# Earlier start-up: paced input loads, statistics interleaved with weight scaling, first x transposes ahead of the group-norm sums

A Trainium2 kernel in raw Bass, reviewed for correctness before it was run.

## The reference

~~~python
import numpy as np
import jax
import jax.numpy as jnp
def _softmax(x, axis=-1):
    return jax.nn.softmax(x, axis=axis)
def _gelu(x):
    return jax.nn.gelu(x, approximate=True)
def _silu(x):
    return jax.nn.silu(x)
def _sigmoid(x):
    return jax.nn.sigmoid(x)
def _layernorm(x, axis=-1, eps=1e-05):
    m = jnp.mean(x, axis=axis, keepdims=True)
    v = jnp.var(x, axis=axis, keepdims=True)
    return (x - m) / jnp.sqrt(v + eps)
def _scatter_add(tgt, idx, src, axis=0):
    return tgt.at[idx].add(src)
def _segment_sum(src, seg, n):
    return jax.ops.segment_sum(src, seg, n)
kernel_name = 'mk_conv_preact_d1_conv_nhwc384_r2_e948ff'
def setup_inputs(seed: int=0):
    np.random.seed(seed)
    _w = jnp.asarray
    def _rec_inputs():
        import jax
        import jax.numpy as jnp
        _gk = jax.random.key(seed)
        x = -9.26e-05 + 0.9999 * jax.random.normal(jax.random.fold_in(_gk, 1), (1, 128, 192, 192), jnp.float32)
        return x
    x = _rec_inputs()
    def _L0_conv_setup():
        import jax, jax.numpy as jnp
        import numpy as np
        N_HEAD = 12
        SCALING = 0.17677669529663687
        key = jax.random.key(seed)
        ks = jax.random.split(key, 6)
        B, R, C, E = (1, 128, 192, 192)
        s = 1.0 / np.sqrt(E)
        return {'x': jax.random.normal(ks[0], (B, R, C, E), dtype=jnp.float32), 'Wq': jax.random.normal(ks[1], (E, E), dtype=jnp.float32) * s, 'Wk': jax.random.normal(ks[2], (E, E), dtype=jnp.float32) * s, 'Wv': jax.random.normal(ks[3], (E, E), dtype=jnp.float32) * s, 'Wq_s': jax.random.normal(ks[4], (E, E), dtype=jnp.float32) * s, 'Wk_s': jax.random.normal(ks[5], (E, E), dtype=jnp.float32) * s, 'res_mask': jnp.ones((B, C), dtype=jnp.int32), 'seq_mask': jnp.ones((B, R), dtype=jnp.int32)}
    _L0_conv_all = _L0_conv_setup()
    _L0_conv_in = {k: v for k, v in _L0_conv_all.items() if k in ('Wq', 'Wk', 'Wv', 'Wq_s', 'Wk_s', 'res_mask', 'seq_mask')}
    del _L0_conv_all
    return {'x': x, 'L0_conv_Wq': _L0_conv_in['Wq'], 'L0_conv_Wk': _L0_conv_in['Wk'], 'L0_conv_Wv': _L0_conv_in['Wv'], 'L0_conv_Wq_s': _L0_conv_in['Wq_s'], 'L0_conv_Wk_s': _L0_conv_in['Wk_s'], 'L0_conv_res_mask': _L0_conv_in['res_mask'], 'L0_conv_seq_mask': _L0_conv_in['seq_mask']}
def reference(x, L0_conv_Wq, L0_conv_Wk, L0_conv_Wv, L0_conv_Wq_s, L0_conv_Wk_s, L0_conv_res_mask, L0_conv_seq_mask):
    import jax
    import jax.numpy as jnp
    def _L0_conv_ref(x, Wq, Wk, Wv, Wq_s, Wk_s, res_mask, seq_mask):
        import jax, jax.numpy as jnp
        import numpy as np
        N_HEAD = 12
        SCALING = 0.17677669529663687
        B, R, C, E = x.shape
        H = N_HEAD
        D = E // H
        NEG = jnp.finfo(x.dtype).min
        scale_s = 1.0 / np.sqrt(D)
        msa = jnp.transpose(x, (0, 2, 1, 3))
        q0 = msa[:, :, 0]
        Qs = (q0 @ Wq_s).reshape(B, C, 1, H, D)
        Qs = jnp.transpose(Qs, (0, 1, 3, 2, 4)) * scale_s
        Ks = (msa @ Wk_s).reshape(B, C, R, H, D)
        Ks = jnp.transpose(Ks, (0, 1, 3, 4, 2))
        QKs = Qs @ Ks
        QKs = jnp.where(seq_mask[:, None, None, None, :] == 0, NEG, QKs)
        sw = jax.nn.softmax(QKs, axis=-1)
        sw = jnp.transpose(sw, (0, 4, 1, 2, 3))
        scaling = SCALING / np.sqrt(C)
        Q = (x @ Wq).reshape(B, R, C, H, D) * scaling * sw
        K = (x @ Wk).reshape(B, R, C, H, D)
        V = (x @ Wv).reshape(B, R, C, H, D)
        QK = jnp.einsum('brihd,brjhd->bhij', Q, K)
        rm = res_mask[:, :, None] * res_mask[:, None, :]
        QK = jnp.where(rm[:, None, :, :] == 0, NEG, QK)
        attn = jax.nn.softmax(QK, axis=-1)
        out = jnp.einsum('bhij,brjhd->brihd', attn, V)
        return out.reshape(B, R, C, E)
    def _gn(v, G=32, eps=1e-05):
        B_, H_, W_, C_ = v.shape
        g = v.reshape(B_, H_, W_, G, C_ // G)
        m = jnp.mean(g, axis=(1, 2, 4), keepdims=True)
        s = jnp.var(g, axis=(1, 2, 4), keepdims=True)
        return ((g - m) / jnp.sqrt(s + eps)).reshape(v.shape)
    def _ln_c(v, eps=1e-06):
        m = jnp.mean(v, axis=-1, keepdims=True)
        s = jnp.var(v, axis=-1, keepdims=True)
        return (v - m) / jnp.sqrt(s + eps)
    def _ln_t(v, eps=1e-05):
        m = jnp.mean(v, axis=-1, keepdims=True)
        s = jnp.var(v, axis=-1, keepdims=True)
        return (v - m) / jnp.sqrt(s + eps)
    def _to_tokens(v):
        B_, H_, W_, C_ = v.shape
        return v.reshape(B_, H_ * W_, C_)
    def _from_tokens(t, like):
        return t.reshape(like.shape)
    x = x + _L0_conv_ref(_gn(x), L0_conv_Wq, L0_conv_Wk, L0_conv_Wv, L0_conv_Wq_s, L0_conv_Wk_s, L0_conv_res_mask, L0_conv_seq_mask)
    return x
_drawn_inputs = setup_inputs
def setup_inputs(seed=0):
    import zlib
    import numpy as np
    out = dict(_drawn_inputs(seed))
    spreads = {}
    factors = {'L0_conv_Wq': 8.0, 'L0_conv_Wk': 8.0, 'L0_conv_Wq_s': 8.0, 'L0_conv_Wk_s': 8.0}
    for name, (base, spread) in spreads.items():
        noise = np.random.default_rng([zlib.crc32(name.encode()), seed]).standard_normal(out[name].shape)
        drawn = base * np.exp(spread * noise) if base else spread * noise
        out[name] = jnp.asarray(drawn.astype(out[name].dtype))
    for name, factor in factors.items():
        out[name] = (out[name] * factor).astype(out[name].dtype)
    return out
~~~

## The kernel before

This version passed the check below.

Parts that the change does not touch are left out, as marked.

~~~python
import concourse.bass as bass
from concourse import mybir
from contextlib import ExitStack
fp32 = mybir.dt.float32
fp16 = mybir.dt.float16
int32 = mybir.dt.int32
ALU = mybir.AluOpType
ACT = mybir.ActivationFunctionType
AX = mybir.AxisListType
R, C, E, H = 128, 192, 192, 12
D = E // H
G, GC = 32, E // 32
P = 128
E1 = E - P
HALF = H // 2
EH = HALF * D
FMAX = 3.4028234663852886e38
EPS = 1e-5
U_SCALE = 0.125
SW_SCALE = 2.0
CI = 8
SI = (2, 4)
NXT = (2, 4)
CW = (2 * EH + E, 2 * EH)
RI = 16
NRC = R // RI
NV = 5
NCH = C // CI
XC = 32
NXC = C // XC
WQ, WK, WV, WQS, WKS = range(5)
def row_column_attention(nc, x, wq, wk, wv, wqs, wks, res_mask, seq_mask, out):
    xs = x.rearrange("b r c e -> (b r) c e")
    outs = out.rearrange("b r c e -> (b r) c e")
    xt_dram = nc.dram_tensor("xt_scratch", [NCH // 2, P, 6 * CI * R], fp16, kind="Internal").ap()
    v0_dram = nc.dram_tensor("v0_scratch", [P, R, 2 * E], fp16, kind="Internal").ap()
    v1_dram = nc.dram_tensor("v1_scratch", [2, E1, R, E], fp16, kind="Internal").ap()
    ctx = ExitStack()
    with ctx:
        def sb(name, shape, dt=fp32):
            return ctx.enter_context(nc.sbuf_tensor(name, shape, dt))
        def sem(name):
            return ctx.enter_context(nc.semaphore(name))
        BIG = sb("BIG", [P, C * E])
        X = BIG[:, :]
        AR = C * E // 2
        QA = BIG[:, 0:AR].bitcast(fp16).rearrange("p (m s) -> p m s", s=2 * C)
        KA = BIG[:, AR:2 * AR].bitcast(fp16).rearrange("p (m s) -> p m s", s=2 * C)
        TT = [BIG[:, c * CI * E:(c + 1) * CI * E].bitcast(fp16).rearrange("p (s t n) -> p t s n", t=3, s=2)
              for c in range(NCH)]
        VN = 3 * RI * E // 2
# ... lines 52 to 55 left out
        XO = [BIG[:, AR + 2 * k * RI * E:AR + 2 * (k + 1) * RI * E].rearrange("p (t r e) -> p t r e", t=2, e=E)
              for k in range(3)]
        EXTRA = sb("EXTRA", [P, 10496])
# ... lines 59 to 64 left out
        XN = [part(CI * E).rearrange("p (t n) -> p t n", t=3) for _ in range(3)]
        place[0] = after_u
        ST = part(G * NXC * 6).rearrange("p (g c s) -> p g c s", g=G, c=NXC)
        X0 = part(2 * E).rearrange("p (t n) -> p t n", t=2)
        AB = part(2 * 256).rearrange("p (t n) -> p t n", t=2)
        row_i = part(C).bitcast(int32)
        DM = part(G * 2 * NXC).rearrange("p (g k) -> p g k", g=G)
        place[0] = after_u + 3 * CI * E
        WKT = part(2 * 256).rearrange("p (t n) -> p t n", t=2)
        QM = part(4 * C).rearrange("p (t a n) -> p t a n", t=2, a=2)
        place[0] = 0
        XT = [part(3 * CI * R // 2).bitcast(fp16) for _ in range(4)]
        VS = [q.rearrange("p (i s) -> p i s", s=2 * E) for q in XT[2:4]]
        at_first = place[0]
        FLAT = part(C * H)
        at_tq = place[0]
        TQ = [part(4 * EH) for _ in range(4)]
        TQ = [[q[:, 0:SI[h] * EH].rearrange("p (m i) -> p m i", i=SI[h]) for q in TQ] for h in range(2)]
        AT = [EXTRA[:, o:o + HALF * 2 * C].bitcast(fp16).rearrange("p (h t n) -> p h t n", h=HALF, t=2)
              for o in (at_first, 0)]
        place[0] = at_tq
        LG = [part(2 * 256).rearrange("p (t n) -> p t n", t=2) for _ in range(2)]
        LLOW = [part(C) for _ in range(2)]
        V0 = V0 + [EXTRA[:, HALF * 2 * C:HALF * 2 * C + RI * E].bitcast(fp16)
                   .rearrange("p (r s e) -> p r s e", s=2, e=E)]
        OLOW = [EXTRA[:, at_tq + k * 512:at_tq + (k + 1) * 512] for k in range(3)]
        SW = sb("SW", [P, C * H])
        V1 = V1 + [SW[:, 0:RI * E // 2].bitcast(fp16).rearrange("p (r e) -> p r e", e=E)]
        W = SW[:, 0:5 * 2 * E].rearrange("p (w t n) -> p w t n", w=5, t=2)
        QX = SW[:, 5 * 2 * E:6 * 2 * E].rearrange("p (t n) -> p t n", t=2)
        WP = sb("WP", [P, 2, 2, sum(CW)], fp16)
        ident = sb("ident", [P, P])
        ones = sb("ones", [P, P])
        M01 = sb("M01", [P, 2, C])
        NEG = sb("NEG", [P, 2, C])
# ... lines 100 to 107 left out
        res01 = col(2)
        parity = col(2)
        mx5, m5t, mxb, rv5, d5 = col(5), col(1), col(5), col(5), col(5)
        alpha = col(1)
        s1, mean, s2, s3, var, y, t_n, y2 = (col(G) for _ in range(8))
        abc = col(6)
        smx, ssum, sinv = col(18), col(18), col(18)
        lmx, lsum, linv = col(2), col(2), col(2)
        row01 = M01[:, 1, :]
        PS = ctx.enter_context(nc.psum_tensor("PS", [P, 8, 512], fp32))
        s_x = [sem(f"x_loaded{c}") for c in range(NXC)]
        s_params = sem("params_loaded")
        STORES = 16 * 7
        N_PARAMS = 5 * 3 + 2 + 4
        s_zero = sem("tiles_zeroed")
        s_const = sem("constants_ready")
        s_dve = sem("vector_step")
        s_wmax = sem("weight_max_ready")
        s_wmaxT = sem("weight_max_transposed")
        s_wd = sem("weight_max_diagonal")
        s_wb = sem("weight_max_everywhere")
        s_rv = sem("weight_scales_ready")
        s_wsc = sem("weights_scaled")
        s_wh = sem("weight_highs_ready")
        s_wl = sem("weight_lows_ready")
        s_wkt = sem("wks_and_x0_transposed")
        s_st1 = sem("row_means_summed")
        s_mm1 = sem("means_added")
        s_st2 = sem("squares_summed")
        s_mm2 = sem("squares_added")
        s_var = sem("variance_ready")
        s_std = sem("deviation_ready")
        s_ab = sem("scale_shift_rows")
        s_abT = sem("scale_shift_columns_psum")
        s_x0n = sem("x0_normalised")
        s_qs = sem("row_queries_psum")
        s_qm = sem("row_queries_masked")
        s_u = sem("score_vectors_psum")
        s_uh = sem("score_vector_highs")
        s_ul = sem("score_vectors_split")
        s_tr = sem("x_transposed")
        s_xn = sem("xnT_ready")
        s_h = sem("xnT_highs")
        s_l = sem("xnT_lows")
        s_sp = sem("xnT_stored")
        s_xc = sem("xnT_odd_tile_ready")
        s_ld = sem("xnT_even_tile_lows")
        s_sc = sem("scores_psum")
# ... lines 156 to 185 left out
        s_out = [sem(f"out_stored{k}") for k in range(3)]
        def when(eng, s, value):
            if not isinstance(value, int) or value > 0:
                eng.wait_ge(s, value)
        NG = [C // n for n in SI]
        SPT = [NXT[h] * CI // SI[h] for h in range(2)]
        TURNS = [NCH // n for n in NXT]
# ... lines 193 to 195 left out
        REGIONS = [[(0, P // (n * CI), C + E1), (P // (n * CI), TURNS[h], E1)] for h, n in enumerate(NXT)]
# ... lines 197 to 203 left out
                dh = dst_h[rows].rearrange("p (i s) -> p i s", s=n)[:, :, off:off + 2]
                dl = dst_l[rows].rearrange("p (i s) -> p i s", s=n)[:, :, off:off + 2]
                if high:
                    ins = eng.activation(dh, s, ACT.Copy, scale=U_SCALE)
                else:
                    ins = eng.scalar_tensor_tensor(dl, s, U_SCALE, dh, ALU.mult, ALU.subtract)
            return ins
        W_PARTS = ((0, WQ, 0, EH), (EH, WK, 0, EH), (2 * EH, WV, 0, E),
                   (CW[0], WQ, EH, EH), (CW[0] + EH, WK, EH, EH))
        U_AT = [1, 2, 3, 4, 5, 6]
        scored_at, scored = {c: [] for c in range(NCH)}, 0
        for c in range(U_AT[-1] + 1, NCH):
            if 2 * scored + 2 <= c - 3:
                scored_at[c].append(scored)
                scored += 1
        scored_at[NCH] = list(range(scored, NCH // 2))
        PARTS = 3
        BLOCKS = C * H // P // PARTS
        PAIRS = NCH // 2 // PARTS
        def part_psum(p):
            return PS[:, 2 * p:2 * p + 2, :].rearrange("p a b -> p (a b)")[:, 0:BLOCKS * P]
        BUF = [4, 0, 1, 2, 3]
        BPC = H
        block = ctx.enter_context(nc.Block())
        @block.sync
        def _(sp):
            for c in range(NXC):
                if c == 1:
                    sp.wait_ge(s_params, 16 * N_PARAMS)
                sp.dma_start(X[:, c * XC * E:(c + 1) * XC * E],
                             xs[:, c * XC:(c + 1) * XC, :].rearrange("r c e -> r (c e)")).then_inc(s_x[c], 16)
            for c in range(0, NCH, 2):
                sp.wait_ge(s_l, c + 2)
                sp.wait_ge(s_ld, c + 2)
                full = xt_dram[c // 2, :, 0:4 * CI * R].rearrange("p (c a n) -> p c a n", a=2, n=512)
                rest = xt_dram[c // 2, :, 4 * CI * R:6 * CI * R].rearrange("p (c a n) -> p c a n", a=2, n=512)
                src = BIG[:, c * CI * E:(c + 2) * CI * E].bitcast(fp16)
                src = src.rearrange("p (c t n) -> p c t n", t=3, n=512)
# ... lines 242 to 245 left out
                for s in range(2):
                    to = rest[s * E1:(s + 1) * E1]
                    sp.dma_start(to[:, :, 0, :], mixed[0:E1, s::2, :]).then_inc(s_sp, 16)
                    sp.dma_start(to[:, :, 1, :], odd[E1:P, s::2, :]).then_inc(s_sp, 16)
            sp.wait_ge(s_sc, NCH // 2)
            sp.wait_ge(s_sp, STORES * NCH // 2)
            def load_xt(h, pair, odd, b):
                src = xt_dram[bass.ds(pair, 1), :, :].rearrange("a p n -> p (a n)")
# ... lines 254 to 272 left out
            for b in range(2):
                load_xt(0, 0, b, b)
            for t0, t1, second in ((1, 9, False), (9, TURNS[0], True)):
                with sp.Fori(t0, t1) as t:
                    for b in range(2):
                        first(t, b, second)
            for b in range(2):
                sp.wait_ge(s_kvl[0], (NCH - 1 + b) * (CI // SI[0]))
                store_v(NCH - 2 + b, b, True)
            for b in range(4):
                if b == 2:
                    for k in range(2):
                        sp.wait_ge(s_vs[k], 32 * (NCH // 2))
                load_xt(1, b // 2, b % 2, b)
            with sp.Fori(1, TURNS[1]) as t:
# ... lines 288 to 332 left out
        def _(pool):
            pool.memset(ident[:, :], 0.0).then_inc(s_zero, 1)
            pool.memset(ones[:, :], 1.0).then_inc(s_const, 1)
            pool.memset(UH1.bitcast(fp32), 0.0).then_inc(s_const, 1)
            pool.memset(UL1.bitcast(fp32), 0.0).then_inc(s_const, 1)
            pool.memset(res_i[:, :], 1).then_inc(s_zero, 1)
            pool.wait_ge(s_zero, 2)
            pool.affine_select(out=ident[:, :], in_=ident[:, :], compare_op=ALU.not_equal, fill=1.0,
                               base=0, pattern=[[-1, P]], channel_multiplier=1).then_inc(s_const, 1)
            pool.wait_ge(s_wh, 1)
            for col0, w, w0, n in W_PARTS:
                pool.tensor_tensor(WP[:, 1, :, col0:col0 + n], W[:, w, :, w0:w0 + n],
                                   WP[:, 0, :, col0:col0 + n], ALU.subtract).then_inc(s_wl, 1)
            for c in range(NCH):
                pool.wait_ge(s_h, c + 1)
                pool.tensor_tensor(TT[c][:, 1:3, 1, :], XN[c % 3][:, 1:3, :], TT[c][:, 1:3, 0, :],
# ... lines 349 to 359 left out
                for hp in range(HALF):
                    m = n * HALF + hp
                    pool.wait_ge(s_ol, m + 1)
                    pool.wait_ge(s_ad, 2 * m + 2)
                    o = XO[n % 3][0:E1, 1, :, hp * 2 * D:(hp + 1) * 2 * D]
                    pool.tensor_tensor(o, o, OLOW[m % 3][0:E1, :].rearrange("p (r e) -> p r e", r=RI),
                                       ALU.add).then_inc(s_lo, 1)
        @block.scalar
        def _(act):
            act.wait_ge(s_zero, 2)
            for k, w in enumerate((wq, wk, wv, wqs, wks)):
                act.dma_start(W[:, k, 0, :], w[0:P, :]).then_inc(s_params, 16)
                act.dma_start(W[0:E1, k, 1, :], w[P:E, :]).then_inc(s_params, 16)
                act.dma_start(W[E1:P, k, 1, :], w[P:E, :]).then_inc(s_params, 16)
            act.dma_start(X0[:, 0, :], xs[0, 0:P, :]).then_inc(s_params, 16)
            act.dma_start(X0[0:E1, 1, :], xs[0, P:C, :]).then_inc(s_params, 16)
            act.dma_start(seq_i[:, :], seq_mask.rearrange("a r -> r a")).then_inc(s_params, 16)
            act.dma_start(res_i[:, 0:1], res_mask[:, 0:P].rearrange("a r -> r a")).then_inc(s_params, 16)
            act.dma_start(res_i[0:E1, 1:2], res_mask[:, P:C].rearrange("a r -> r a")).then_inc(s_params, 16)
            act.dma_start(row_i, res_mask.partition_broadcast(P).rearrange("p a r -> p (a r)")
                          ).then_inc(s_params, 16)
            act.wait_ge(s_rv, 1)
            for k in range(5):
                ins = nc.scalar.mul(W[:, k, :, :], W[:, k, :, :], rv5[:, k:k + 1])
            ins.then_inc(s_wsc, 1)
            act.wait_ge(s_wsc, 1)
            for col0, w, w0, n in W_PARTS:
                ins = nc.scalar.copy(WP[:, 0, :, col0:col0 + n], W[:, w, :, w0:w0 + n])
            ins.then_inc(s_wh, 1)
            act.wait_ge(s_var, 1)
            nc.scalar.activation(t_n, var, ACT.Sqrt).then_inc(s_std, 1)
            def xn_high(c):
                act.wait_ge(s_xn, c + 1)
                act.wait_ge(s_xc, c + 1)
                nc.scalar.copy(TT[c][:, :, 0, :], XN[c % 3]).then_inc(s_h, 1)
            act.wait_ge(s_const, 4)
            act.wait_ge(s_x0n, 1)
            for c in range(NCH):
                act.wait_ge(s_tr, c + 1)
                when(act, s_l, c - 2)
                when(act, s_ld, c - 2)
                nc.scalar.activation(XN[c % 3][:, 2, :], PS[:, 3 * (c % 2) + 2, :], ACT.Identity,
                                     bias=abc[:, 5:6], scale=abc[:, 2:3]).then_inc(s_xc, 1)
                if c:
                    xn_high(c - 1)
                if c in U_AT:
                    k = U_AT.index(c)
                    act.wait_ge(s_u, k + 1)
                    u_out(nc.scalar, PS[:, 6:8, :], k, True).then_inc(s_uh, 1)
            xn_high(NCH - 1)
            for p in range(PARTS):
                act.wait_ge(s_ssh, p + 1)
# ... lines 412 to 416 left out
            for h in range(2):
# ... lines 418 to 420 left out
                def body(t):
                    for g in range(SPT[h]):
                        n = SPT[h] * t + g
                        ps = projected(h, g)
                        b, at = divmod(g * SI[h], CI)
                        act.wait_ge(s_pj[h], n + 1)
                        if h == 0:
                            if at == 0:
                                when(act, s_vs[b], 32 * t)
                            nc.scalar.copy(VS[b][:, at:at + SI[h], 0:E],
                                           ps[:, :, 2 * EH:2 * EH + E]).then_inc(s_kvh[h], 1)
                        nc.scalar.copy(KA[:, :, bass.ds(SI[h] * n, SI[h])],
# ... lines 433 to 444 left out
                for k in range(HALF):
                    act.wait_ge(s_qk[h], k + 1)
                    when(act, s_lr[h], k - 1)
                    nc.scalar.copy(LLOW[k % 2][0:E1, :], PS[E1:P, 2 * (k % 2) + 1, 0:C]).then_inc(s_ll[h], 1)
                    act.wait_ge(s_ls[h], k + 1)
# ... lines 450 to 453 left out
            for m in range(NRC * HALF):
                act.wait_ge(s_av, 2 * m + 2)
                when(act, s_lo, m - 2)
                nc.scalar.activation(OLOW[m % 3][0:E1, :], PS[E1:P, (2 * m + 1) % 8, :], ACT.Copy,
                                     scale=mxb[0:E1, WV:WV + 1]).then_inc(s_ol, 1)
        @block.vector
        def _(dve):
            v = nc.vector
            count = [0]
            def step(ins):
                count[0] += 1
                ins.then_inc(s_dve, 1)
                dve.wait_ge(s_dve, count[0])
            def statistics(c):
                dve.wait_ge(s_x[c], 16)
                xv = X[:, c * XC * E:(c + 1) * XC * E].rearrange("p (i e) -> p i e", e=E)
                for g in range(G):
                    ins = v.bn_stats(ST[:, g, c, :], xv[:, :, g * GC:(g + 1) * GC])
                return ins
            statistics(0)
            dve.wait_ge(s_const, 4)
            dve.wait_ge(s_params, 16 * N_PARAMS)
            v.tensor_scalar(res01, res_i[:, :], 0, None, ALU.not_equal)
            v.tensor_scalar(seq01, seq_i[:, :], 0, None, ALU.not_equal)
            step(v.tensor_scalar(row01, row_i, 0, None, ALU.not_equal))
            v.tensor_scalar(M01[:, 0, :], row01, res01[:, 0:1], None, ALU.mult)
            step(v.tensor_scalar(seqneg, seq01, -1.0, FMAX, ALU.add, ALU.mult))
            step(v.tensor_scalar(M01[:, 1, :], row01, res01[:, 1:2], None, ALU.mult))
            v.tensor_scalar(NEG[:, :, :], M01[:, :, :], -1.0, FMAX, ALU.add, ALU.mult)
            v.tensor_reduce(parity, ident[:, :].rearrange("p (g a s) -> p a g s", a=2, s=D), AX.XY, ALU.add)
            v.tensor_reduce(mx5, W.rearrange("p w t n -> p w (t n)"), AX.X, ALU.max,
                            apply_absolute_value=True).then_inc(s_wmax, 1)
            dve.wait_ge(s_wmaxT, 1)
            step(v.tensor_reduce(m5t[0:5, :], PS[0:5, 0, 0:P], AX.X, ALU.max))
            v.tensor_scalar(d5[0:5, :], ident[0:5, 0:5], m5t[0:5, :], None, ALU.mult).then_inc(s_wd, 1)
            dve.wait_ge(s_wb, 1)
            step(v.tensor_scalar(mxb, PS[:, 1, 0:5], 1e-30, None, ALU.max))
            v.reciprocal(rv5, mxb).then_inc(s_rv, 1)
            step(v.tensor_tensor(alpha, mxb[:, WQ:WQ + 1], mxb[:, WK:WK + 1], ALU.mult))
            step(v.tensor_scalar(alpha, alpha, 0.17677669529663687 / C ** 0.5 / SW_SCALE, None, ALU.mult))
            step(v.tensor_tensor(seqscale, mxb[:, WQS:WQS + 1], mxb[:, WKS:WKS + 1], ALU.mult))
            step(v.tensor_scalar(seqscale, seqscale, seq01, 1.0 / D ** 0.5 / U_SCALE, ALU.mult, ALU.mult))
            dve.wait_ge(s_wkt, 1)
            v.tensor_copy(WKT[:, 0, :], PS[:, 2, 0:256])
            step(v.tensor_copy(WKT[0:E1, 1, :], PS[0:E1, 2, 256:512]))
            for c in range(1, NXC):
                ins = statistics(c)
            step(ins)
            sv = ST.rearrange("p g c (a s) -> p g (c a) s", s=3)
            K = 2 * NXC
            n_sub = XC * GC // 2
            v.tensor_reduce(s1, sv[:, :, :, 1], AX.X, ALU.add).then_inc(s_st1, 1)
            step(v.tensor_reduce(s3, sv[:, :, :, 2], AX.X, ALU.add))
            dve.wait_ge(s_mm1, 1)
            step(v.tensor_scalar(mean, PS[:, 1, 0:G], 1.0 / (K * R), None, ALU.mult))
            step(v.tensor_tensor(DM, sv[:, :, :, 1], mean.unsqueeze(2).to_broadcast([P, G, K]), ALU.subtract))
            step(v.tensor_tensor(DM, DM, DM, ALU.mult))
            step(v.tensor_reduce(s2, DM, AX.X, ALU.add))
            v.scalar_tensor_tensor(s2, s2, float(n_sub), s3, ALU.mult, ALU.add).then_inc(s_st2, 1)
            dve.wait_ge(s_mm2, 1)
            v.tensor_scalar(var, PS[:, 0, 0:G], 1.0 / (n_sub * K * R), EPS, ALU.mult,
                            ALU.add).then_inc(s_var, 1)
            dve.wait_ge(s_std, 1)
            step(v.reciprocal(y, t_n))
            step(v.tensor_tensor(t_n, y, y, ALU.mult))
            step(v.tensor_tensor(t_n, t_n, var, ALU.mult))
            step(v.tensor_scalar(t_n, t_n, -0.5, 1.5, ALU.mult, ALU.add))
            step(v.tensor_tensor(y, y, t_n, ALU.mult))
            step(v.scalar_tensor_tensor(y2, mean, -1.0, y, ALU.mult, ALU.mult))
            for k, q in enumerate((y, y2)):
                step(v.tensor_copy(AB[:, k, 0:E].rearrange("p (g s) -> p g s", s=GC),
                                   q.unsqueeze(2).to_broadcast([P, G, GC])))
            v.tensor_copy(AB[:, :, E:256], AB[:, :, 0:E1]).then_inc(s_ab, 1)
            dve.wait_ge(s_abT, 1)
            step(v.tensor_copy(abc, PS[:, 7, 0:6]))
            v.tensor_scalar(QX[:, 0, :], PS[:, 6, 0:C], abc[:, 0:1], abc[:, 3:4], ALU.mult, ALU.add)
            v.tensor_scalar(QX[0:E1, 1, :], PS[0:E1, 6, C:2 * C], abc[0:E1, 1:2], abc[0:E1, 4:5],
                            ALU.mult, ALU.add).then_inc(s_x0n, 1)
            dve.wait_ge(s_qs, 1)
            for a in range(2):
                v.tensor_scalar(QM[:, 0, a, :], PS[:, 7, 0:C], parity[:, a:a + 1], None, ALU.mult)
            for a in range(2):
                ins = v.tensor_scalar(QM[0:E1, 1, a, :], PS[0:E1, 7, C:2 * C], parity[0:E1, a:a + 1], None,
                                      ALU.mult)
            ins.then_inc(s_qm, 1)
            def score(m):
                if m == 0:
                    dve.wait_ge(s_wl, len(W_PARTS))
                dve.wait_ge(s_sc, m + 1)
                v.tensor_scalar(SW[:, 2 * m * CI * H:2 * (m + 1) * CI * H], PS[:, 6 + m % 2, 0:2 * CI * H],
                                seqscale, seqneg, ALU.mult, ALU.add).then_inc(s_se, 1)
            def low(c):
                dve.wait_ge(s_h, c + 1)
                v.tensor_tensor(TT[c][:, 0, 1, :], XN[c % 3][:, 0, :], TT[c][:, 0, 0, :],
                                ALU.subtract).then_inc(s_ld, 1)
            for c in range(NCH):
                dve.wait_ge(s_tr, c + 1)
                when(dve, s_l, c - 2)
                when(dve, s_ld, c - 2)
                for k in range(2):
                    ins = v.tensor_scalar(XN[c % 3][:, k, :], PS[:, 3 * (c % 2) + k, :], abc[:, k:k + 1],
                                          abc[:, 3 + k:4 + k], ALU.mult, ALU.add)
                ins.then_inc(s_xn, 1)
                if c >= 2:
                    low(c - 2)
                if c in U_AT:
                    k = U_AT.index(c)
                    dve.wait_ge(s_uh, k + 1)
                    u_out(v, PS[:, 6:8, :], k, False).then_inc(s_ul, 1)
                for k in scored_at.get(c - 1, []):
                    score(k)
            low(NCH - 2)
            for m in scored_at[NCH - 1]:
                score(m)
            low(NCH - 1)
            def part(p):
                cols = slice(p * BLOCKS, (p + 1) * BLOCKS)
                return (FLAT.rearrange("p (k r) -> p k r", r=R)[:, cols, :], smx[:, cols], ssum[:, cols],
                        sinv[:, cols])
            for p in range(PARTS):
# ... lines 574 to 576 left out
                step(v.tensor_reduce(top, st, AX.X, ALU.max))
                dve.wait_ge(s_l, NCH if p == PARTS - 1 else NCH - 1)
                v.tensor_tensor(flat, st, top.unsqueeze(2).to_broadcast([P, BLOCKS, R]),
                                ALU.subtract).then_inc(s_ssh, 1)
                if p < len(scored_at[NCH]):
                    score(scored_at[NCH][p])
            for p in range(PARTS):
                flat, _, total, inv = part(p)
                dve.wait_ge(s_sex, p + 1)
                step(v.tensor_reduce(total, flat, AX.X, ALU.add))
                step(v.reciprocal(inv, total))
                step(v.tensor_scalar(inv, inv, SW_SCALE, None, ALU.mult))
                v.tensor_tensor(flat, flat, inv.unsqueeze(2).to_broadcast([P, BLOCKS, R]),
                                ALU.mult).then_inc(s_snm, 1)
            dve.wait_ge(s_sw, 1)
            for h in range(2):
                def body(t):
                    for g in range(SPT[h]):
                        n = SPT[h] * t + g
                        si = SI[h]
                        ps = projected(h, g)
                        b, at = divmod(g * si, CI)
                        dve.wait_ge(s_kvh[h], (2 - h) * (n + 1))
                        when(dve, s_ql[h], n - 3)
                        swv = SW[:, bass.ds(si * n * H, si * H)].rearrange("p (i m) -> p m i", m=H)
                        swv = swv[:, h * HALF:(h + 1) * HALF, :]
# ... lines 603 to 606 left out
                        if h == 0:
                            vs = VS[b][:, at:at + si, :]
                            v.tensor_tensor(vs[:, :, E:2 * E], ps[:, :, 2 * EH:2 * EH + E], vs[:, :, 0:E],
                                            ALU.subtract)
# ... lines 611 to 656 left out
            for m in range(NRC * BPC):
# ... lines 658 to 663 left out
                v.scalar_tensor_tensor(o, PS[0:rows, m % 8, :].rearrange("p (r e) -> p r e", r=RI),
                                       mxb[0:rows, WV:WV + 1], o, ALU.mult, ALU.add).then_inc(s_ad, 1)
        @block.tensor
        def _(pe):
            mm = nc.tensor.matmul
            pe.wait_ge(s_const, 4)
            pe.wait_ge(s_wmax, 1)
            nc.tensor.transpose(PS[0:5, 0, 0:P], mx5, ident[:, :]).then_inc(s_wmaxT, 1)
            pe.wait_ge(s_wd, 1)
            mm(PS[:, 1, 0:5], ones[0:5, :], d5[0:5, :], start=True, stop=True).then_inc(s_wb, 1)
            pe.wait_ge(s_wsc, 1)
            nc.tensor.transpose(PS[:, 2, 0:P], W[:, WKS, 0, 0:P], ident[:, :])
            nc.tensor.transpose(PS[:, 2, P:E], W[0:E1, WKS, 1, 0:P], ident[0:E1, 0:E1])
            nc.tensor.transpose(PS[:, 2, E:256], W[0:E1, WKS, 0, 0:P], ident[0:E1, 0:E1])
            nc.tensor.transpose(PS[0:E1, 2, 256:384], W[:, WKS, 0, P:E], ident[:, :])
            nc.tensor.transpose(PS[0:E1, 2, 384:448], W[0:E1, WKS, 1, P:E], ident[0:E1, 0:E1])
            nc.tensor.transpose(PS[0:E1, 2, 448:512], W[0:E1, WKS, 0, P:E], ident[0:E1, 0:E1])
            nc.tensor.transpose(PS[:, 6, 0:P], X0[:, 0, 0:P], ident[:, :])
            nc.tensor.transpose(PS[:, 6, P:C], X0[0:E1, 1, 0:P], ident[0:E1, 0:E1])
            nc.tensor.transpose(PS[0:E1, 6, C:C + P], X0[:, 0, P:E], ident[:, :])
            nc.tensor.transpose(PS[0:E1, 6, C + P:2 * C], X0[0:E1, 1, P:E], ident[0:E1, 0:E1]).then_inc(s_wkt, 1)
            pe.wait_ge(s_st1, 1)
            mm(PS[:, 1, 0:G], ones[:, :], s1, start=True, stop=True).then_inc(s_mm1, 1)
            pe.wait_ge(s_st2, 1)
            mm(PS[:, 0, 0:G], ones[:, :], s2, start=True, stop=True).then_inc(s_mm2, 1)
            pe.wait_ge(s_ab, 1)
            for k in range(2):
                for t, e0 in enumerate((0, P, E1)):
                    ins = mm(PS[:, 7, 3 * k + t:3 * k + t + 1], AB[0:1, k, e0:e0 + P],
                             ones[0:1, 0:1], start=True, stop=True)
            ins.then_inc(s_abT, 1)
            def row_queries():
                pe.wait_ge(s_x0n, 1)
                for m, (lo, n) in enumerate(((0, P), (P, E1))):
                    po = PS[0:n, 7, m * C:(m + 1) * C]
                    mm(po, W[:, WQS, 0, lo:lo + n], QX[:, 0, :], start=True, stop=False)
                    ins = mm(po, W[0:E1, WQS, 1, lo:lo + n], QX[0:E1, 1, :], start=False, stop=True)
                ins.then_inc(s_qs, 1)
            def score_vectors(k):
                pe.wait_ge(s_qm, 1)
                when(pe, s_ul, k)
                for hd in (2 * k, 2 * k + 1):
                    t, row, par = hd // 8, 32 * ((hd % 8) // 2), hd % 2
                    for o, n, e0, cols in ((0, C // 2, 0, QM[row:row + 32, t, par, 0:C:2]),
                                           (C // 2, C // 2, E1, QM[row:row + 32, t, par, 1:C:2]),
                                           (C, C, P, QM[row:row + 32, t, par, :])):
                        ins = mm(PS[:, 6 + par, o:o + n], WKT[row:row + 32, t, e0:e0 + P], cols,
                                 start=True, stop=True)
                ins.then_inc(s_u, 1)
            def scores(m):
                pe.wait_ge(s_l, 2 * m + 2)
                pe.wait_ge(s_ld, 2 * m + 2)
                pe.wait_ge(s_ul, len(U_AT))
                when(pe, s_se, m - 1)
                first = True
                for q in range(CI):
                    j = m * CI + q
                    tt, q2 = TT[2 * m + q // (CI // 2)], q % (CI // 2)
                    for a in range(2):
                        for s, u in ((0, UH0), (0, UL0), (1, UH0)):
                            mm(PS[:, 6 + m % 2, (2 * q + a) * H:(2 * q + a + 1) * H],
                               tt[:, 2 * a, s, q2 * P:(q2 + 1) * P],
                               u[:, (a * C // 2 + j) * H:(a * C // 2 + j + 1) * H],
                               start=first, stop=False, skip_group_check=True)
                            first = False
                    for s, u in ((0, UH1), (0, UL1), (1, UH1)):
                        ins = mm(PS[:, 6 + m % 2, 2 * q * H:(2 * q + 2) * H], tt[:, 1, s, q2 * P:(q2 + 1) * P],
                                 u[:, j * 2 * H:(j + 1) * 2 * H], start=False, stop=True,
                                 skip_group_check=True)
                ins.then_inc(s_sc, 1)
            for c in range(NCH):
                b = c % 2
                when(pe, s_xn, c - 1)
                when(pe, s_xc, c - 1)
                for q in range(CI // 2):
                    for k in range(3):
                        at = (c * CI + 2 * q) * E + k * P
                        ins = nc.tensor.transpose(PS[:, 3 * b + k, q * P:(q + 1) * P], X[:, at:at + P],
                                                  ident[:, :])
                ins.then_inc(s_tr, 1)
                if c == 0:
                    row_queries()
                if c in U_AT:
                    score_vectors(U_AT.index(c))
                for k in scored_at[c]:
                    scores(k)
            def part_transposes(p, src):
                for k in range(BLOCKS):
                    ins = nc.tensor.transpose(part_psum(p)[:, k * P:(k + 1) * P],
                                              src[:, (p * BLOCKS + k) * P:(p * BLOCKS + k + 1) * P], ident[:, :])
                return ins
            for p in range(PARTS):
                pe.wait_ge(s_xn, NCH if p else NCH - 1)
                pe.wait_ge(s_xc, NCH if p else NCH - 1)
                pe.wait_ge(s_se, PAIRS * (p + 1))
                part_transposes(p, SW).then_inc(s_stt, 1)
                if p < len(scored_at[NCH]):
                    scores(scored_at[NCH][p])
            for p in range(PARTS):
                pe.wait_ge(s_snm, p + 1)
                part_transposes(p, FLAT).then_inc(s_swt, 1)
            pe.wait_ge(s_wl, len(W_PARTS))
            for h in range(2):
                wc = slice(h * CW[0], h * CW[0] + CW[h])
                def body(t):
                    for g in range(SPT[h]):
                        n = SPT[h] * t + g
                        b, at = divmod(g * SI[h], CI)
                        if at == 0:
                            pe.wait_ge(s_xt[h][b], 32 * (t + 1))
                        when(pe, s_kvl[h], n - 3)
                        if h == 0 and isinstance(t, int) and g < PARTS:
                            pe.wait_ge(s_sw, g + 1)
                        ps = projected(h, g)
                        for i in range(SI[h]):
                            il = at + i
                            po = ps[:, i, 0:CW[h]]
                            slot = (il % 2) * (CI // 2) + il // 2
                            xh0 = XT[b][:, slot * R:(slot + 1) * R]
                            xl0 = XT[b][:, (CI + slot) * R:(CI + slot + 1) * R]
                            x1 = XT[b][:, (2 * CI + slot) * R:(2 * CI + slot + 1) * R]
                            mm(po, xh0, WP[:, 0, 0, wc], start=True, stop=False)
                            mm(po, xh0, WP[:, 1, 0, wc], start=False, stop=False)
                            mm(po, xl0, WP[:, 0, 0, wc], start=False, stop=False)
                            mm(po, x1, WP[:, 0, 1, wc], start=False, stop=False)
                            ins = mm(po, x1, WP[:, 1, 1, wc], start=False, stop=True)
                        ins.then_inc(s_pj[h], 1)
                body(0)
                with pe.Fori(1, TURNS[h]) as t:
                    body(t)
                def transposes(k):
                    lg = LG[k % 2]
                    pe.wait_ge(s_at[h], k + 1)
                    when(pe, s_atl[h], k - 1)
                    pb = PS[:, 4 + k % 2, :]
                    nc.tensor.transpose(pb[:, 0:P], lg[:, 0, 0:P], ident[:, :])
                    nc.tensor.transpose(pb[:, P:C], lg[0:E1, 1, 0:P], ident[0:E1, 0:E1])
                    nc.tensor.transpose(pb[:, C:C + P], lg[:, 0, P:256], ident[:, :])
                    nc.tensor.transpose(pb[:, C + P:2 * C], lg[0:E1, 1, P:256],
                                        ident[0:E1, 0:E1]).then_inc(s_att[h], 1)
                pe.wait_ge(s_ql[h], NG[h])
                pe.wait_ge(s_kvl[h], NG[h])
# ... lines 806 to 846 left out
_INS = ["x", "L0_conv_Wq", "L0_conv_Wk", "L0_conv_Wv", "L0_conv_Wq_s", "L0_conv_Wk_s",
        "L0_conv_res_mask", "L0_conv_seq_mask"]
def kernel(**inputs):
# ... lines 850 to 855 left out
    for name in _INS:
        a = _np.ascontiguousarray(inputs[name])
        arrays[f"in_{name}"] = a
        args.append(nc.dram_tensor(f"in_{name}", a.shape, _mybir.dt.from_np(a.dtype), kind="ExternalInput").ap())
    args.append(nc.dram_tensor("out_x", (1, R, C, E), _mybir.dt.float32, kind="ExternalOutput").ap())
# ... lines 861 to 864 left out
~~~

## The change

The change shortens the serial start of the kernel. Weight loads no longer wait for the Pool memsets, and the later x chunks start once about half of the parameter loads have landed. The Vector engine fills its waits in the weight-maximum chain with `bn_stats` work on chunks 1 and 2. The Tensor engine transposes the first two x tiles before the group-norm sums, which move to spare columns of PSUM bank 6, and the row-query masking and score-vector steps shift later to match.

~~~diff
--- before.py
+++ after.py
@@ -114,8 +114,9 @@
         smx, ssum, sinv = col(18), col(18), col(18)
         lmx, lsum, linv = col(2), col(2), col(2)
         row01 = M01[:, 1, :]
         PS = ctx.enter_context(nc.psum_tensor("PS", [P, 8, 512], fp32))
+        GS = PS[:, 6, 2 * C:2 * C + 2 * G].rearrange("p (a g) -> p a g", a=2)
         s_x = [sem(f"x_loaded{c}") for c in range(NXC)]
         s_params = sem("params_loaded")
         STORES = 16 * 7
         N_PARAMS = 5 * 3 + 2 + 4
@@ -130,8 +131,9 @@
         s_wsc = sem("weights_scaled")
         s_wh = sem("weight_highs_ready")
         s_wl = sem("weight_lows_ready")
         s_wkt = sem("wks_and_x0_transposed")
+        s_wkr = sem("wks_transposed_read")
         s_st1 = sem("row_means_summed")
         s_mm1 = sem("means_added")
         s_st2 = sem("squares_summed")
         s_mm2 = sem("squares_added")
@@ -209,9 +211,9 @@
                     ins = eng.scalar_tensor_tensor(dl, s, U_SCALE, dh, ALU.mult, ALU.subtract)
             return ins
         W_PARTS = ((0, WQ, 0, EH), (EH, WK, 0, EH), (2 * EH, WV, 0, E),
                    (CW[0], WQ, EH, EH), (CW[0] + EH, WK, EH, EH))
-        U_AT = [1, 2, 3, 4, 5, 6]
+        U_AT = [2, 3, 4, 5, 6, 7]
         scored_at, scored = {c: [] for c in range(NCH)}, 0
         for c in range(U_AT[-1] + 1, NCH):
             if 2 * scored + 2 <= c - 3:
                 scored_at[c].append(scored)
@@ -228,9 +230,9 @@
         @block.sync
         def _(sp):
             for c in range(NXC):
                 if c == 1:
-                    sp.wait_ge(s_params, 16 * N_PARAMS)
+                    sp.wait_ge(s_params, 16 * (N_PARAMS // 2))
                 sp.dma_start(X[:, c * XC * E:(c + 1) * XC * E],
                              xs[:, c * XC:(c + 1) * XC, :].rearrange("r c e -> r (c e)")).then_inc(s_x[c], 16)
             for c in range(0, NCH, 2):
                 sp.wait_ge(s_l, c + 2)
@@ -365,16 +367,16 @@
                     pool.tensor_tensor(o, o, OLOW[m % 3][0:E1, :].rearrange("p (r e) -> p r e", r=RI),
                                        ALU.add).then_inc(s_lo, 1)
         @block.scalar
         def _(act):
-            act.wait_ge(s_zero, 2)
             for k, w in enumerate((wq, wk, wv, wqs, wks)):
                 act.dma_start(W[:, k, 0, :], w[0:P, :]).then_inc(s_params, 16)
                 act.dma_start(W[0:E1, k, 1, :], w[P:E, :]).then_inc(s_params, 16)
                 act.dma_start(W[E1:P, k, 1, :], w[P:E, :]).then_inc(s_params, 16)
             act.dma_start(X0[:, 0, :], xs[0, 0:P, :]).then_inc(s_params, 16)
             act.dma_start(X0[0:E1, 1, :], xs[0, P:C, :]).then_inc(s_params, 16)
             act.dma_start(seq_i[:, :], seq_mask.rearrange("a r -> r a")).then_inc(s_params, 16)
+            act.wait_ge(s_zero, 2)
             act.dma_start(res_i[:, 0:1], res_mask[:, 0:P].rearrange("a r -> r a")).then_inc(s_params, 16)
             act.dma_start(res_i[0:E1, 1:2], res_mask[:, P:C].rearrange("a r -> r a")).then_inc(s_params, 16)
             act.dma_start(row_i, res_mask.partition_broadcast(P).rearrange("p a r -> p (a r)")
                           ).then_inc(s_params, 16)
@@ -463,12 +465,12 @@
             def step(ins):
                 count[0] += 1
                 ins.then_inc(s_dve, 1)
                 dve.wait_ge(s_dve, count[0])
-            def statistics(c):
+            def statistics(c, groups=(0, G)):
                 dve.wait_ge(s_x[c], 16)
                 xv = X[:, c * XC * E:(c + 1) * XC * E].rearrange("p (i e) -> p i e", e=E)
-                for g in range(G):
+                for g in range(*groups):
                     ins = v.bn_stats(ST[:, g, c, :], xv[:, :, g * GC:(g + 1) * GC])
                 return ins
             statistics(0)
             dve.wait_ge(s_const, 4)
@@ -482,37 +484,40 @@
             v.tensor_scalar(NEG[:, :, :], M01[:, :, :], -1.0, FMAX, ALU.add, ALU.mult)
             v.tensor_reduce(parity, ident[:, :].rearrange("p (g a s) -> p a g s", a=2, s=D), AX.XY, ALU.add)
             v.tensor_reduce(mx5, W.rearrange("p w t n -> p w (t n)"), AX.X, ALU.max,
                             apply_absolute_value=True).then_inc(s_wmax, 1)
+            statistics(1, (0, G // 2))
             dve.wait_ge(s_wmaxT, 1)
             step(v.tensor_reduce(m5t[0:5, :], PS[0:5, 0, 0:P], AX.X, ALU.max))
             v.tensor_scalar(d5[0:5, :], ident[0:5, 0:5], m5t[0:5, :], None, ALU.mult).then_inc(s_wd, 1)
+            statistics(1, (G // 2, G))
             dve.wait_ge(s_wb, 1)
             step(v.tensor_scalar(mxb, PS[:, 1, 0:5], 1e-30, None, ALU.max))
             v.reciprocal(rv5, mxb).then_inc(s_rv, 1)
             step(v.tensor_tensor(alpha, mxb[:, WQ:WQ + 1], mxb[:, WK:WK + 1], ALU.mult))
             step(v.tensor_scalar(alpha, alpha, 0.17677669529663687 / C ** 0.5 / SW_SCALE, None, ALU.mult))
             step(v.tensor_tensor(seqscale, mxb[:, WQS:WQS + 1], mxb[:, WKS:WKS + 1], ALU.mult))
             step(v.tensor_scalar(seqscale, seqscale, seq01, 1.0 / D ** 0.5 / U_SCALE, ALU.mult, ALU.mult))
+            statistics(2)
             dve.wait_ge(s_wkt, 1)
             v.tensor_copy(WKT[:, 0, :], PS[:, 2, 0:256])
-            step(v.tensor_copy(WKT[0:E1, 1, :], PS[0:E1, 2, 256:512]))
-            for c in range(1, NXC):
+            v.tensor_copy(WKT[0:E1, 1, :], PS[0:E1, 2, 256:512]).then_inc(s_wkr, 1)
+            for c in range(3, NXC):
                 ins = statistics(c)
             step(ins)
             sv = ST.rearrange("p g c (a s) -> p g (c a) s", s=3)
             K = 2 * NXC
             n_sub = XC * GC // 2
             v.tensor_reduce(s1, sv[:, :, :, 1], AX.X, ALU.add).then_inc(s_st1, 1)
             step(v.tensor_reduce(s3, sv[:, :, :, 2], AX.X, ALU.add))
             dve.wait_ge(s_mm1, 1)
-            step(v.tensor_scalar(mean, PS[:, 1, 0:G], 1.0 / (K * R), None, ALU.mult))
+            step(v.tensor_scalar(mean, GS[:, 0, :], 1.0 / (K * R), None, ALU.mult))
             step(v.tensor_tensor(DM, sv[:, :, :, 1], mean.unsqueeze(2).to_broadcast([P, G, K]), ALU.subtract))
             step(v.tensor_tensor(DM, DM, DM, ALU.mult))
             step(v.tensor_reduce(s2, DM, AX.X, ALU.add))
             v.scalar_tensor_tensor(s2, s2, float(n_sub), s3, ALU.mult, ALU.add).then_inc(s_st2, 1)
             dve.wait_ge(s_mm2, 1)
-            v.tensor_scalar(var, PS[:, 0, 0:G], 1.0 / (n_sub * K * R), EPS, ALU.mult,
+            v.tensor_scalar(var, GS[:, 1, :], 1.0 / (n_sub * K * R), EPS, ALU.mult,
                             ALU.add).then_inc(s_var, 1)
             dve.wait_ge(s_std, 1)
             step(v.reciprocal(y, t_n))
             step(v.tensor_tensor(t_n, y, y, ALU.mult))
@@ -528,15 +533,16 @@
             step(v.tensor_copy(abc, PS[:, 7, 0:6]))
             v.tensor_scalar(QX[:, 0, :], PS[:, 6, 0:C], abc[:, 0:1], abc[:, 3:4], ALU.mult, ALU.add)
             v.tensor_scalar(QX[0:E1, 1, :], PS[0:E1, 6, C:2 * C], abc[0:E1, 1:2], abc[0:E1, 4:5],
                             ALU.mult, ALU.add).then_inc(s_x0n, 1)
-            dve.wait_ge(s_qs, 1)
-            for a in range(2):
-                v.tensor_scalar(QM[:, 0, a, :], PS[:, 7, 0:C], parity[:, a:a + 1], None, ALU.mult)
-            for a in range(2):
-                ins = v.tensor_scalar(QM[0:E1, 1, a, :], PS[0:E1, 7, C:2 * C], parity[0:E1, a:a + 1], None,
-                                      ALU.mult)
-            ins.then_inc(s_qm, 1)
+            def mask_row_queries():
+                dve.wait_ge(s_qs, 1)
+                for a in range(2):
+                    v.tensor_scalar(QM[:, 0, a, :], PS[:, 7, 0:C], parity[:, a:a + 1], None, ALU.mult)
+                for a in range(2):
+                    ins = v.tensor_scalar(QM[0:E1, 1, a, :], PS[0:E1, 7, C:2 * C], parity[0:E1, a:a + 1], None,
+                                          ALU.mult)
+                ins.then_inc(s_qm, 1)
             def score(m):
                 if m == 0:
                     dve.wait_ge(s_wl, len(W_PARTS))
                 dve.wait_ge(s_sc, m + 1)
@@ -553,8 +559,10 @@
                 for k in range(2):
                     ins = v.tensor_scalar(XN[c % 3][:, k, :], PS[:, 3 * (c % 2) + k, :], abc[:, k:k + 1],
                                           abc[:, 3 + k:4 + k], ALU.mult, ALU.add)
                 ins.then_inc(s_xn, 1)
+                if c == 1:
+                    mask_row_queries()
                 if c >= 2:
                     low(c - 2)
                 if c in U_AT:
                     k = U_AT.index(c)
@@ -681,12 +689,25 @@
             nc.tensor.transpose(PS[:, 6, 0:P], X0[:, 0, 0:P], ident[:, :])
             nc.tensor.transpose(PS[:, 6, P:C], X0[0:E1, 1, 0:P], ident[0:E1, 0:E1])
             nc.tensor.transpose(PS[0:E1, 6, C:C + P], X0[:, 0, P:E], ident[:, :])
             nc.tensor.transpose(PS[0:E1, 6, C + P:2 * C], X0[0:E1, 1, P:E], ident[0:E1, 0:E1]).then_inc(s_wkt, 1)
+            def x_transposes(c):
+                when(pe, s_xn, c - 1)
+                when(pe, s_xc, c - 1)
+                for q in range(CI // 2):
+                    for k in range(3):
+                        at = (c * CI + 2 * q) * E + k * P
+                        ins = nc.tensor.transpose(PS[:, 3 * (c % 2) + k, q * P:(q + 1) * P], X[:, at:at + P],
+                                                  ident[:, :])
+                ins.then_inc(s_tr, 1)
+            pe.wait_ge(s_wkr, 1)
+            pe.wait_ge(s_x[0], 16)
+            x_transposes(0)
+            x_transposes(1)
             pe.wait_ge(s_st1, 1)
-            mm(PS[:, 1, 0:G], ones[:, :], s1, start=True, stop=True).then_inc(s_mm1, 1)
+            mm(GS[:, 0, :], ones[:, :], s1, start=True, stop=True).then_inc(s_mm1, 1)
             pe.wait_ge(s_st2, 1)
-            mm(PS[:, 0, 0:G], ones[:, :], s2, start=True, stop=True).then_inc(s_mm2, 1)
+            mm(GS[:, 1, :], ones[:, :], s2, start=True, stop=True).then_inc(s_mm2, 1)
             pe.wait_ge(s_ab, 1)
             for k in range(2):
                 for t, e0 in enumerate((0, P, E1)):
                     ins = mm(PS[:, 7, 3 * k + t:3 * k + t + 1], AB[0:1, k, e0:e0 + P],
@@ -730,24 +751,15 @@
                         ins = mm(PS[:, 6 + m % 2, 2 * q * H:(2 * q + 2) * H], tt[:, 1, s, q2 * P:(q2 + 1) * P],
                                  u[:, j * 2 * H:(j + 1) * 2 * H], start=False, stop=True,
                                  skip_group_check=True)
                 ins.then_inc(s_sc, 1)
-            for c in range(NCH):
-                b = c % 2
-                when(pe, s_xn, c - 1)
-                when(pe, s_xc, c - 1)
-                for q in range(CI // 2):
-                    for k in range(3):
-                        at = (c * CI + 2 * q) * E + k * P
-                        ins = nc.tensor.transpose(PS[:, 3 * b + k, q * P:(q + 1) * P], X[:, at:at + P],
-                                                  ident[:, :])
-                ins.then_inc(s_tr, 1)
-                if c == 0:
-                    row_queries()
+            row_queries()
+            for c in range(2, NCH):
+                x_transposes(c)
                 if c in U_AT:
                     score_vectors(U_AT.index(c))
-                for k in scored_at[c]:
-                    scores(k)
+                for m in scored_at[c]:
+                    scores(m)
             def part_transposes(p, src):
                 for k in range(BLOCKS):
                     ins = nc.tensor.transpose(part_psum(p)[:, k * P:(k + 1) * P],
                                               src[:, (p * BLOCKS + k) * P:(p * BLOCKS + k + 1) * P], ident[:, :])
~~~

## The check

The check is the build for the chip, then a run in the instruction-level simulator with its race detector on. The run must end, and the outputs must be finite and agree with the reference within bounds. The ways it can end:

A. it passes
B. a data race: two accesses to the same memory (SBUF, PSUM or DRAM) that nothing orders, a PSUM bank conflict among them
C. a semaphore race: a wait that different increments can meet, or an increment or clear that is not ordered with a wait and can change what the wait sees
D. deadlock or hang: instructions wait on each other for ever, whether the build finds the cycle, the simulator stops, or the run times out
E. NaN or inf turns up in an output or on the way
F. wrong values: finite, but they differ from the reference by more than the check allows
G. a read of memory that was never written or still holds another tile's data, or an access out of bounds
H. the build refuses the kernel: no space, an operand or instruction that the hardware rules do not allow, or a check of the builder such as low-precision accumulation
I. the chip stops the program with an error

## The review, before the run

**PSUM banks 0 to 5.** `x_transposes(0)` and `x_transposes(1)` now run before the group statistics. Bank 0 (weight maximum) and bank 1 (`mxb`) were read in earlier `step` calls. Bank 2 is read by the two `WKT` copies, and the second carries `.then_inc(s_wkr, 1)`. PE waits for `s_wkr`, so all three banks are free. Safe.

**Bank 6.** `GS` takes columns 384 to 447, and the transposed X0 takes columns 0 to 383. A `start=True` matmul clears written-bits over the bank, not data (the Trainium skill, PSUM page), so X0 stays readable. DVE waits on `s_mm1` and `s_mm2` while PE writes, so there is no collision. `mean` is read before `s_st2`. Safe.

**Bank 7.** `abc` is read before `s_x0n`, and `row_queries` waits for that. `mask_row_queries` reads before `s_qm`, and `score_vectors` waits for that. Safe.

**X data.** Tiles 0 and 1 cover images 0 to 15, which lie inside the 32-image chunk 0. PE has `pe.wait_ge(s_x[0], 16)`. Later tiles follow `s_st1`, which comes after all six `statistics` chunks. Chunk 1 is done in two halves of 16 groups, chunk 2 once, and 3 to 5 in the loop, so `ST` is complete.

**Overlays in EXTRA.** XN shares space with ST, X0, AB, row_i and DM. ACT writes XN only after `s_x0n`, when all their readers are done. WKT and QM lie beyond the three XN tiles. The four U tiles come to 4608 columns, so X0 starts past what the UH1 and UL1 memsets write.

**Moved `s_zero` wait.** It protects `res_i`, whose DMAs still follow it. The 18 earlier DMAs target W, X0 and `seq_i`, which no Pool memset touches.

**Order and deadlock.** PE runs tiles 0 and 1, the sums, `row_queries`, then tile 2, which needs `s_xn` and `s_xc` at 1. DVE masks at c=1, after `s_qs`, which PE gives before tile 2. `score_vectors(0)` runs at c=2. With `U_AT` ending at 7, scores 0 to 3 fall at c=8, 9, 10, 11, then 4 to 9 at c=13, 15, 17, 19, 21, 23. Scores 10 and 11 stay for the tail, as before. Score 0 needs `s_ul` at 6, which DVE gives in its tile 7. No cycle.

**Numerics.** Same operations on the same operands.

**Least trusted: the pacing wait.** SP now has `sp.wait_ge(s_params, 16 * (N_PARAMS // 2))`. `N_PARAMS` is 21, so it waits for 160 of 336. The ACT queue issues 18 DMAs on this one semaphore without any wait, then three more after `s_zero`. Nothing limits the number in flight to ten.

The Trainium skill's DMA page says completion is not FIFO per issuing engine, and that DMAs sharing a semaphore can fill each other's counts. So 160 can come from any ten whole DMAs, or from partial counts of more. The old value of 336 could be met only by all of them.

SP reads none of the parameter data after this wait, so no value can be wrong. The wait is still a threshold that different increments can meet, and the check's race detector is on.

The rest of the code avoids this form. `s_x` has one semaphore per chunk although all chunks use one queue. `s_xt`, `s_vs` and `s_out` have one semaphore per slot, and `s_sp` is awaited at its full total. No line closes this suspicion. A separate semaphore for the first group of loads, awaited in full, would.

Chances: A 17%, B 5%, C 71%, D 2%, E 1%, F 2%, G 1%, H 1%, I 0%.

Forecast: C

## The result

The version failed with a semaphore race.

~~~text
SemaphoreRace: SP (I-54) waits for semaphore $106 params_loaded >= 160, which can be met by Activation (I-1240) (incremented it to 16), Activation (I-1241) (incremented it to 32), Activation (I-1242) (incremented it to 48), Activation (I-1243) (incremented it to 64), Activation (I-1244) (incremented it to 80), Activation (I-1245) (incremented it to 96), Activation (I-1246) (incremented it to 112), Activation (I-1247) (incremented it to 128), Activation (I-1248) (incremented it to 144), Activation (I-1249) (incremented it to 160) and also by Activation (I-1251) (incremented it to 192), Activation (I-1252) (incremented it to 208), Activation (I-1253) (incremented it to 224), Activation (I-1254) (incremented it to 240), Activation (I-1255) (incremented it to 256), Activation (I-1256) (incremented it to 272), Activation (I-1257) (incremented it to 288), Activation (I-1259) (incremented it to 304), Activation (I-1260) (incremented it to 320), Activation (I-1261) (incremented it to 336): on hardware the wait may pass after either.
~~~

## The repair

A later version passed the same check. Against the failing version:

~~~diff
--- before.py
+++ after.py
@@ -113,19 +113,21 @@
         abc = col(6)
         smx, ssum, sinv = col(18), col(18), col(18)
         lmx, lsum, linv = col(2), col(2), col(2)
         row01 = M01[:, 1, :]
         PS = ctx.enter_context(nc.psum_tensor("PS", [P, 8, 512], fp32))
         GS = PS[:, 6, 2 * C:2 * C + 2 * G].rearrange("p (a g) -> p a g", a=2)
         s_x = [sem(f"x_loaded{c}") for c in range(NXC)]
         s_params = sem("params_loaded")
         STORES = 16 * 7
-        N_PARAMS = 5 * 3 + 2 + 4
+        s_wld = sem("weights_loaded")
+        N_WEIGHTS = 5 * 3
+        N_PARAMS = 2 + 4
         s_zero = sem("tiles_zeroed")
         s_const = sem("constants_ready")
         s_dve = sem("vector_step")
         s_wmax = sem("weight_max_ready")
         s_wmaxT = sem("weight_max_transposed")
         s_wd = sem("weight_max_diagonal")
         s_wb = sem("weight_max_everywhere")
         s_rv = sem("weight_scales_ready")
         s_wsc = sem("weights_scaled")
@@ -225,19 +227,19 @@
         def part_psum(p):
             return PS[:, 2 * p:2 * p + 2, :].rearrange("p a b -> p (a b)")[:, 0:BLOCKS * P]
         BUF = [4, 0, 1, 2, 3]
         BPC = H
         block = ctx.enter_context(nc.Block())
         @block.sync
         def _(sp):
             for c in range(NXC):
                 if c == 1:
-                    sp.wait_ge(s_params, 16 * (N_PARAMS // 2))
+                    sp.wait_ge(s_wld, 16 * N_WEIGHTS)
                 sp.dma_start(X[:, c * XC * E:(c + 1) * XC * E],
                              xs[:, c * XC:(c + 1) * XC, :].rearrange("r c e -> r (c e)")).then_inc(s_x[c], 16)
             for c in range(0, NCH, 2):
                 sp.wait_ge(s_l, c + 2)
                 sp.wait_ge(s_ld, c + 2)
                 full = xt_dram[c // 2, :, 0:4 * CI * R].rearrange("p (c a n) -> p c a n", a=2, n=512)
                 rest = xt_dram[c // 2, :, 4 * CI * R:6 * CI * R].rearrange("p (c a n) -> p c a n", a=2, n=512)
                 src = BIG[:, c * CI * E:(c + 2) * CI * E].bitcast(fp16)
                 src = src.rearrange("p (c t n) -> p c t n", t=3, n=512)
@@ -363,21 +365,21 @@
                     m = n * HALF + hp
                     pool.wait_ge(s_ol, m + 1)
                     pool.wait_ge(s_ad, 2 * m + 2)
                     o = XO[n % 3][0:E1, 1, :, hp * 2 * D:(hp + 1) * 2 * D]
                     pool.tensor_tensor(o, o, OLOW[m % 3][0:E1, :].rearrange("p (r e) -> p r e", r=RI),
                                        ALU.add).then_inc(s_lo, 1)
         @block.scalar
         def _(act):
             for k, w in enumerate((wq, wk, wv, wqs, wks)):
-                act.dma_start(W[:, k, 0, :], w[0:P, :]).then_inc(s_params, 16)
-                act.dma_start(W[0:E1, k, 1, :], w[P:E, :]).then_inc(s_params, 16)
-                act.dma_start(W[E1:P, k, 1, :], w[P:E, :]).then_inc(s_params, 16)
+                act.dma_start(W[:, k, 0, :], w[0:P, :]).then_inc(s_wld, 16)
+                act.dma_start(W[0:E1, k, 1, :], w[P:E, :]).then_inc(s_wld, 16)
+                act.dma_start(W[E1:P, k, 1, :], w[P:E, :]).then_inc(s_wld, 16)
             act.dma_start(X0[:, 0, :], xs[0, 0:P, :]).then_inc(s_params, 16)
             act.dma_start(X0[0:E1, 1, :], xs[0, P:C, :]).then_inc(s_params, 16)
             act.dma_start(seq_i[:, :], seq_mask.rearrange("a r -> r a")).then_inc(s_params, 16)
             act.wait_ge(s_zero, 2)
             act.dma_start(res_i[:, 0:1], res_mask[:, 0:P].rearrange("a r -> r a")).then_inc(s_params, 16)
             act.dma_start(res_i[0:E1, 1:2], res_mask[:, P:C].rearrange("a r -> r a")).then_inc(s_params, 16)
             act.dma_start(row_i, res_mask.partition_broadcast(P).rearrange("p a r -> p (a r)")
                           ).then_inc(s_params, 16)
             act.wait_ge(s_rv, 1)
@@ -468,18 +470,19 @@
                 dve.wait_ge(s_dve, count[0])
             def statistics(c, groups=(0, G)):
                 dve.wait_ge(s_x[c], 16)
                 xv = X[:, c * XC * E:(c + 1) * XC * E].rearrange("p (i e) -> p i e", e=E)
                 for g in range(*groups):
                     ins = v.bn_stats(ST[:, g, c, :], xv[:, :, g * GC:(g + 1) * GC])
                 return ins
             statistics(0)
             dve.wait_ge(s_const, 4)
+            dve.wait_ge(s_wld, 16 * N_WEIGHTS)
             dve.wait_ge(s_params, 16 * N_PARAMS)
             v.tensor_scalar(res01, res_i[:, :], 0, None, ALU.not_equal)
             v.tensor_scalar(seq01, seq_i[:, :], 0, None, ALU.not_equal)
             step(v.tensor_scalar(row01, row_i, 0, None, ALU.not_equal))
             v.tensor_scalar(M01[:, 0, :], row01, res01[:, 0:1], None, ALU.mult)
             step(v.tensor_scalar(seqneg, seq01, -1.0, FMAX, ALU.add, ALU.mult))
             step(v.tensor_scalar(M01[:, 1, :], row01, res01[:, 1:2], None, ALU.mult))
             v.tensor_scalar(NEG[:, :, :], M01[:, :, :], -1.0, FMAX, ALU.add, ALU.mult)
             v.tensor_reduce(parity, ident[:, :].rearrange("p (g a s) -> p a g s", a=2, s=D), AX.XY, ALU.add)
~~~

## Which parts matter

Each of these was run through the same check:

- only the part of the repair at lines 122 to 122 (from `N_PARAMS = 5 * 3 + 2 + 4`) of the failing version: failed with a semaphore race, as before
- the repair without its part at lines 234 to 234 (from `sp.wait_ge(s_params, 16 * (N_PARAMS // 2))`) of the failing version: failed with a semaphore race, as before
- the repair without its part at lines 372 to 374 (from `act.dma_start(W[:, k, 0, :], w[0:P, :]).then_inc(s_params, 16)`) of the failing version: deadlocked ("DeadlockException: Deadlock detected! / simulate(): machine quiescent with 55 timeline(s) still parked — deadlock: /   core 0 I-1263: parked on SemWait { wait: SyncWait { sync_type: semaphore, id: 115, ant_name: Some("weight_scales_ready"), wait_mode: sem_ge_imm, wait_value: Some(1), wait_reg: None }, receive_overhead_ns: 8 }")
- the repair without its part at lines 477 to 477 (from `dve.wait_ge(s_params, 16 * N_PARAMS)`) of the failing version: passed the check

## Why

The fault is one wait on SP: `sp.wait_ge(s_params, 16 * (N_PARAMS // 2))`. With `N_PARAMS = 5 * 3 + 2 + 4` that is 16 × 10 = 160, on a semaphore that reaches 16 × 21 = 336.

All 21 loads on the Activation queue end in `.then_inc(s_params, 16)`. The first 18 are issued with no wait between them: 15 for weights, two for X0 and one for `seq_i`. The last three follow `act.wait_ge(s_zero, 2)`. No line holds the eleventh and later loads back until SP has passed, so a count of 160 names no particular ten loads.

In issue order the tenth increment belongs to the first load of `wqs` (three loads per weight, k = 3). The message names that order, I-1240 to I-1249, "incremented it to 160". It then lists later increments, from I-1251 to I-1261, that can meet the same wait. The old wait for 336 needed every increment and was unambiguous.

The message leaves out the eleventh increment, to 176, and does not say why. Nothing shown settles that.

The repair gives the 15 weight loads their own semaphore, `s_wld`, and SP waits for `16 * N_WEIGHTS` = 240, which is its full total. The other six loads stay on `s_params`, now awaited by DVE in full at 96. The runs of parts decide what matters:

- **`N_PARAMS` and the new names alone:** still a semaphore race. All 21 loads remain on `s_params`, while SP waits for 48 and DVE for 96.
- **The repair without the SP line:** still a semaphore race. SP waits for 16 × (6 // 2) = 48 of the 96 on `s_params`. Splitting the semaphore does not help while the wait asks for part of a total.
- **The repair without the moved weight increments:** deadlock. In code order, Activation issues its loads and then reaches `act.wait_ge(s_rv, 1)`. DVE reaches `dve.wait_ge(s_wld, 16 * N_WEIGHTS)` before its `v.reciprocal(rv5, mxb).then_inc(s_rv, 1)`. Nothing increments `s_wld`, so DVE never gets there and Activation parks on `weight_scales_ready`. It is a missing increment, not a cycle.
- **The repair without DVE's wait on `s_wld`:** passed. This line does not remove the reported fault.

So this repair needs the SP line, the moved increments and the matching counts together. It makes the wait mean one definite thing, all weights landed, and does not merely hide the report.

DVE's extra wait has another use. Once the weight loads leave `s_params`, no other DVE wait ahead of the `mx5` reduction counts them. A later load that uses fewer SDMA engines does not vouch for an earlier one on the same queue, by the Trainium skill's page "DMA: Bandwidth & Descriptors". Why the check accepts its absence is not shown.

A smaller repair would restore `16 * N_PARAMS` on SP and keep one semaphore (not run). It would hold back the later x chunks until all parameters land.

The rest of the change has nothing to do with the message: the GS columns, the `U_AT` shift, the early transposes and the interleaved statistics. All of it stays in the version that passed.

## On a chip

Wrong values are unlikely from this wait: it only delays the x loads into `X`, which neither read nor overwrite the parameter data, and DVE still waited for all 336, so only start times could vary. That rests on the code. The ambiguity itself is real by the Trainium skill's DMA page, where HWDGE completion is not FIFO and loads sharing a semaphore fill each other's counts, so a consumer that relied on such a wait could read stale data.

## The review in hindsight

The review was right. The deciding step was to turn the expression into numbers, "it waits for 160 of 336", and then to count the loads issued with nothing holding them: "Nothing limits the number in flight to ten."

It also kept apart two questions that are easily merged. It noted that "SP reads none of the parameter data after this wait, so no value can be wrong", and still did not close the suspicion, because the wait could be met by different increments. Comparing it with the kernel's other DMA semaphores, one per chunk or slot or awaited at the full total, supported that.

The remedy it named, "A separate semaphore for the first group of loads, awaited in full", is what the passing repair does. The run without the repair's SP line bears out the words "awaited in full".

## What to carry to other kernels

When a wait on a shared DMA semaphore is lowered below its total, count every increment that can be in flight at that point. If more than the awaited number can arrive with nothing ordering them, the wait names no definite set; here the check refused it although the wait was only for pacing. Give the awaited group its own semaphore and wait for its full count; a separate semaphore with a partial wait still failed here. When moving increments, revisit every waiter on both the old and the new semaphore: waits on the new one deadlocked when its increments were not moved, and a wait on the old one no longer counts the moved ones.
